# First version of a four-layer conditioned residual stack: polyphase Winograd grouped convolutions, per-sample expert mixes, and a five-engine software pipeline with hand-placed semaphores

A Trainium2 kernel in raw Bass, reviewed for correctness before it was run.

## The reference

~~~python
import numpy as np
import jax
import jax.numpy as jnp
def _softmax(x, axis=-1):
    return jax.nn.softmax(x, axis=axis)
def _gelu(x):
    return jax.nn.gelu(x, approximate=True)
def _silu(x):
    return jax.nn.silu(x)
def _sigmoid(x):
    return jax.nn.sigmoid(x)
def _layernorm(x, axis=-1, eps=1e-05):
    m = jnp.mean(x, axis=axis, keepdims=True)
    v = jnp.var(x, axis=axis, keepdims=True)
    return (x - m) / jnp.sqrt(v + eps)
def _scatter_add(tgt, idx, src, axis=0):
    return tgt.at[idx].add(src)
def _segment_sum(src, seg, n):
    return jax.ops.segment_sum(src, seg, n)
kernel_name = 'mk_cond_resid_d4_seqx_r2_3bbf1d'
def setup_inputs(seed: int=0):
    np.random.seed(seed)
    _w = jnp.asarray
    def _rec_inputs():
        import jax
        import jax.numpy as jnp
        _rk = jax.random.key(seed)
        x = -0.000125 + 0.9999 * jax.random.normal(jax.random.fold_in(_rk, 1), (128, 128, 2048), jnp.float32)
        _lenS = 128 - jax.random.randint(jax.random.fold_in(_rk, 7), (128,), 0, max(1, 128 // 4) + 1, jnp.int32)
        _lenS2 = 128 - jax.random.randint(jax.random.fold_in(_rk, 8), (128,), 0, max(1, 128 // 4) + 1, jnp.int32)
        cond_128 = 0.0061147 + 1.02565 * jax.random.normal(jax.random.fold_in(_rk, 11), (128, 128), jnp.float32)
        fside_S_0 = -0.022604 + 0.987366 * jax.random.normal(jax.random.fold_in(_rk, 12), (128,), jnp.float32)
        return (x, cond_128, fside_S_0)
    x, cond_128, fside_S_0 = _rec_inputs()
    def _L0_cond_setup():
        import jax, jax.numpy as jnp
        import numpy as np
        from jax import lax
        N, C_IN, L = (32, 128, 2048)
        C_OUT, K, GROUPS = (128, 9, 4)
        C_DIM, PAD, STRIDE = (128, 4, 1)
        key = jax.random.key(seed)
        k1, k2, k3, k4, k5 = jax.random.split(key, 5)
        x = jax.random.normal(k1, (N, C_IN, L), dtype=jnp.float32)
        c = jax.random.normal(k2, (N, C_DIM), dtype=jnp.float32)
        weight = jax.random.normal(k3, (C_OUT, C_IN // GROUPS, K), dtype=jnp.float32)
        c_weight = jax.random.normal(k4, (C_OUT, C_DIM), dtype=jnp.float32)
        bias = jax.random.normal(k5, (C_OUT,), dtype=jnp.float32)
        return {'x': x, 'c': c, 'weight': weight, 'c_weight': c_weight, 'bias': bias}
    _L0_cond_all = _L0_cond_setup()
    _L0_cond_in = {k: v for k, v in _L0_cond_all.items() if k in ('weight', 'c_weight')}
    del _L0_cond_all
    def _L1_cond_setup():
        import jax, jax.numpy as jnp
        import numpy as np
        K = 8
        T = 1.0
        D_EMBD = 128
        IN_C = 128
        OUT_C = 128
        BS = 32
        H = 2048
        HID = 128
        key = jax.random.key(seed)
        ks = jax.random.split(key, 10)
        s = lambda fan_in: 1.0 / np.sqrt(fan_in)
        return {'x': jax.random.normal(ks[0], (BS, IN_C, H), dtype=jnp.float32), 'embedding': jax.random.normal(ks[1], (BS, D_EMBD), dtype=jnp.float32), 'W0': jax.random.normal(ks[2], (D_EMBD, HID), dtype=jnp.float32) * s(D_EMBD), 'b0': jnp.zeros((HID,), dtype=jnp.float32), 'W1': jax.random.normal(ks[3], (HID, HID), dtype=jnp.float32) * s(HID), 'b1': jnp.zeros((HID,), dtype=jnp.float32), 'W2': jax.random.normal(ks[4], (HID, K), dtype=jnp.float32) * s(HID), 'b2': jnp.zeros((K,), dtype=jnp.float32), 'weight': jax.random.normal(ks[5], (K, OUT_C, IN_C, 1), dtype=jnp.float32) * s(IN_C), 'bias_k': jax.random.normal(ks[6], (K, OUT_C), dtype=jnp.float32) * 0.1}
    _L1_cond_all = _L1_cond_setup()
    _L1_cond_in = {k: v for k, v in _L1_cond_all.items() if k in ('W0', 'b0', 'W1', 'b1', 'W2', 'b2', 'weight', 'bias_k')}
    del _L1_cond_all
    def _L2_cond_setup():
        import jax, jax.numpy as jnp
        import numpy as np
        from jax import lax
        N, C_IN, L = (32, 128, 2048)
        C_OUT, K, GROUPS = (128, 9, 4)
        C_DIM, PAD, STRIDE = (128, 4, 1)
        key = jax.random.key(seed)
        k1, k2, k3, k4, k5 = jax.random.split(key, 5)
        x = jax.random.normal(k1, (N, C_IN, L), dtype=jnp.float32)
        c = jax.random.normal(k2, (N, C_DIM), dtype=jnp.float32)
        weight = jax.random.normal(k3, (C_OUT, C_IN // GROUPS, K), dtype=jnp.float32)
        c_weight = jax.random.normal(k4, (C_OUT, C_DIM), dtype=jnp.float32)
        bias = jax.random.normal(k5, (C_OUT,), dtype=jnp.float32)
        return {'x': x, 'c': c, 'weight': weight, 'c_weight': c_weight, 'bias': bias}
    _L2_cond_all = _L2_cond_setup()
    _L2_cond_in = {k: v for k, v in _L2_cond_all.items() if k in ('weight', 'c_weight')}
    del _L2_cond_all
    def _L3_cond_setup():
        import jax, jax.numpy as jnp
        import numpy as np
        K = 8
        T = 1.0
        D_EMBD = 128
        IN_C = 128
        OUT_C = 128
        BS = 32
        H = 2048
        HID = 128
        key = jax.random.key(seed)
        ks = jax.random.split(key, 10)
        s = lambda fan_in: 1.0 / np.sqrt(fan_in)
        return {'x': jax.random.normal(ks[0], (BS, IN_C, H), dtype=jnp.float32), 'embedding': jax.random.normal(ks[1], (BS, D_EMBD), dtype=jnp.float32), 'W0': jax.random.normal(ks[2], (D_EMBD, HID), dtype=jnp.float32) * s(D_EMBD), 'b0': jnp.zeros((HID,), dtype=jnp.float32), 'W1': jax.random.normal(ks[3], (HID, HID), dtype=jnp.float32) * s(HID), 'b1': jnp.zeros((HID,), dtype=jnp.float32), 'W2': jax.random.normal(ks[4], (HID, K), dtype=jnp.float32) * s(HID), 'b2': jnp.zeros((K,), dtype=jnp.float32), 'weight': jax.random.normal(ks[5], (K, OUT_C, IN_C, 1), dtype=jnp.float32) * s(IN_C), 'bias_k': jax.random.normal(ks[6], (K, OUT_C), dtype=jnp.float32) * 0.1}
    _L3_cond_all = _L3_cond_setup()
    _L3_cond_in = {k: v for k, v in _L3_cond_all.items() if k in ('W0', 'b0', 'W1', 'b1', 'W2', 'b2', 'weight', 'bias_k')}
    del _L3_cond_all
    return {'x': x, 'cond_128': cond_128, 'fside_S_0': fside_S_0, 'L0_cond_weight': _L0_cond_in['weight'], 'L0_cond_c_weight': _L0_cond_in['c_weight'], 'L1_cond_W0': _L1_cond_in['W0'], 'L1_cond_b0': _L1_cond_in['b0'], 'L1_cond_W1': _L1_cond_in['W1'], 'L1_cond_b1': _L1_cond_in['b1'], 'L1_cond_W2': _L1_cond_in['W2'], 'L1_cond_b2': _L1_cond_in['b2'], 'L1_cond_weight': _L1_cond_in['weight'], 'L1_cond_bias_k': _L1_cond_in['bias_k'], 'L2_cond_weight': _L2_cond_in['weight'], 'L2_cond_c_weight': _L2_cond_in['c_weight'], 'L3_cond_W0': _L3_cond_in['W0'], 'L3_cond_b0': _L3_cond_in['b0'], 'L3_cond_W1': _L3_cond_in['W1'], 'L3_cond_b1': _L3_cond_in['b1'], 'L3_cond_W2': _L3_cond_in['W2'], 'L3_cond_b2': _L3_cond_in['b2'], 'L3_cond_weight': _L3_cond_in['weight'], 'L3_cond_bias_k': _L3_cond_in['bias_k']}
def reference(x, cond_128, fside_S_0, L0_cond_weight, L0_cond_c_weight, L1_cond_W0, L1_cond_b0, L1_cond_W1, L1_cond_b1, L1_cond_W2, L1_cond_b2, L1_cond_weight, L1_cond_bias_k, L2_cond_weight, L2_cond_c_weight, L3_cond_W0, L3_cond_b0, L3_cond_W1, L3_cond_b1, L3_cond_W2, L3_cond_b2, L3_cond_weight, L3_cond_bias_k):
    import jax
    import jax.numpy as jnp
    def _L0_cond_ref(x, c, weight, c_weight, bias):
        import jax, jax.numpy as jnp
        import numpy as np
        from jax import lax
        N, C_IN, L = (32, 128, 2048)
        C_OUT, K, GROUPS = (128, 9, 4)
        C_DIM, PAD, STRIDE = (128, 4, 1)
        out = lax.conv_general_dilated(x, weight, window_strides=(STRIDE,), padding=[(PAD, PAD)], dimension_numbers=('NCH', 'OIH', 'NCH'), feature_group_count=GROUPS)
        ctx = jnp.einsum('nd,od->no', c, c_weight)
        out = out + ctx[:, :, None] + bias[None, :, None]
        return out
    def _L1_cond_ref(x, embedding, W0, b0, W1, b1, W2, b2, weight, bias_k):
        import jax, jax.numpy as jnp
        import numpy as np
        K = 8
        T = 1.0
        D_EMBD = 128
        IN_C = 128
        OUT_C = 128
        BS = 32
        H = 2048
        HID = 128
        h = jax.nn.gelu(embedding @ W0 + b0, approximate=False)
        h = jax.nn.gelu(h @ W1 + b1, approximate=False)
        att = jax.nn.softmax((h @ W2 + b2) / T, axis=-1)
        agg_w = jnp.einsum('bk,koi->boi', att, weight[..., 0])
        agg_b = att @ bias_k
        out = jnp.einsum('boi,bih->boh', agg_w, x) + agg_b[:, :, None]
        return out
    def _L2_cond_ref(x, c, weight, c_weight, bias):
        import jax, jax.numpy as jnp
        import numpy as np
        from jax import lax
        N, C_IN, L = (32, 128, 2048)
        C_OUT, K, GROUPS = (128, 9, 4)
        C_DIM, PAD, STRIDE = (128, 4, 1)
        out = lax.conv_general_dilated(x, weight, window_strides=(STRIDE,), padding=[(PAD, PAD)], dimension_numbers=('NCH', 'OIH', 'NCH'), feature_group_count=GROUPS)
        ctx = jnp.einsum('nd,od->no', c, c_weight)
        out = out + ctx[:, :, None] + bias[None, :, None]
        return out
    def _L3_cond_ref(x, embedding, W0, b0, W1, b1, W2, b2, weight, bias_k):
        import jax, jax.numpy as jnp
        import numpy as np
        K = 8
        T = 1.0
        D_EMBD = 128
        IN_C = 128
        OUT_C = 128
        BS = 32
        H = 2048
        HID = 128
        h = jax.nn.gelu(embedding @ W0 + b0, approximate=False)
        h = jax.nn.gelu(h @ W1 + b1, approximate=False)
        att = jax.nn.softmax((h @ W2 + b2) / T, axis=-1)
        agg_w = jnp.einsum('bk,koi->boi', att, weight[..., 0])
        agg_b = att @ bias_k
        out = jnp.einsum('boi,bih->boh', agg_w, x) + agg_b[:, :, None]
        return out
    x = x + _L0_cond_ref(x, cond_128, L0_cond_weight, L0_cond_c_weight, fside_S_0)
    x = x + _L1_cond_ref(x, cond_128, L1_cond_W0, L1_cond_b0, L1_cond_W1, L1_cond_b1, L1_cond_W2, L1_cond_b2, L1_cond_weight, L1_cond_bias_k)
    x = x + _L2_cond_ref(x, cond_128, L2_cond_weight, L2_cond_c_weight, fside_S_0)
    x = x + _L3_cond_ref(x, cond_128, L3_cond_W0, L3_cond_b0, L3_cond_W1, L3_cond_b1, L3_cond_W2, L3_cond_b2, L3_cond_weight, L3_cond_bias_k)
    return x
_drawn_inputs = setup_inputs
def setup_inputs(seed=0):
    import zlib
    import numpy as np
    out = dict(_drawn_inputs(seed))
    spreads = {'L1_cond_b0': (0.0, 0.611),
     'L1_cond_b1': (0.0, 0.436),
     'L1_cond_b2': (0.0, 0.346),
     'L3_cond_b0': (0.0, 0.53),
     'L3_cond_b1': (0.0, 0.357),
     'L3_cond_b2': (0.0, 0.275)}
    factors = {'L1_cond_bias_k': 35.953, 'L3_cond_bias_k': 64.0}
    for name, (base, spread) in spreads.items():
        noise = np.random.default_rng([zlib.crc32(name.encode()), seed]).standard_normal(out[name].shape)
        drawn = base * np.exp(spread * noise) if base else spread * noise
        out[name] = jnp.asarray(drawn.astype(out[name].dtype))
    for name, factor in factors.items():
        out[name] = (out[name] * factor).astype(out[name].dtype)
    return out
~~~

## The kernel

A first version; none has passed the check yet.

The kernel fuses two grouped 9-tap convolutions and two attention-weighted 1x1 mixes, with every residual folded into the weights. Each convolution is split into four phases so that it becomes a 3-tap F(2,3) Winograd convolution with a contraction of 128. A prologue computes the MLP attention, biases and mixed weights, using the `y`, `dif` and `outb` buffers as scratch. After that, pairs of samples flow through a rolled loop in which the front layers of pair `i` overlap the back layers of pair `i-1`, ordered by counting semaphores.

~~~python
from contextlib import ExitStack
import concourse.bass as bass
from concourse import mybir
F32 = mybir.dt.float32
ALU = mybir.AluOpType
ACT = mybir.ActivationFunctionType
AX = mybir.AxisListType
P = 128
GROUPS = 4
CG = P // GROUPS
PH = 4
HALVES = 2
BANK = 512
PB = 2
KIND_ORDER = (1, 2, 0, 3)
def conditioned_layers(nc, x, emb_t, eye, fside, conv_w, ctx_w, mlp, out):
    B, C, L = x.shape
    S = L // PH
    R = S // 2
    TAPS = conv_w[0].shape[0]
    HALO = TAPS // 2
    PAIRS = B // PB
    EXPERTS = mlp[0]["w2"].shape[1]
    CHUNK = 4 * BANK
    CHUNKS = 2 * P * P // CHUNK
    assert C == P and B == P and S == BANK and PB * R == BANK and TAPS == 2 * PH + 1 and PAIRS > 4
    mix_dram = [nc.dram_tensor(f"mix_dram{m}", (B, P * P), F32).ap() for m in range(2)]
    with ExitStack() as ctx:
        def sb(name, shape):
            return ctx.enter_context(nc.sbuf_tensor(name, shape, F32))
        def sem(name):
            return ctx.enter_context(nc.semaphore(name))
        xin = sb("xin", [P, PB, L])
        xph = [sb(f"xph{v}", [P, GROUPS, PB, S + 2]) for v in range(2)]
        dif = [sb(f"dif{v}", [P, 4, GROUPS, PB, R]) for v in range(2)]
        y = [sb(f"y{v}", [P, PH, PB, S]) for v in range(2)]
        outb = sb("outb", [P, PB, L])
        half = sb("half", [P, 2, 2, BANK])
        mid = sb("mid", [P, 2, 2, BANK])
        wino = [sb(f"wino{v}", [P, 4, GROUPS, PH, CG]) for v in range(2)]
        mixw = [sb(f"mixw{m}", [P, PB, P]) for m in range(2)]
        conv_bias = [sb(f"conv_bias{v}", [P, B]) for v in range(2)]
        mix_bias1 = sb("mix_bias1", [P, GROUPS, B])
        mix_bias3 = sb("mix_bias3", [P, B])
        psum = ctx.enter_context(nc.psum_tensor("psum", [P, HALVES, 4, BANK], F32))
        blocks = [y[v][:].rearrange("p j b s -> p (j b s)")[:, 0:3 * BANK].rearrange(
            "p (m g j o) -> p m g j o", m=3, g=GROUPS, j=PH) for v in range(2)]
        room = [y[v][:].rearrange("p j b s -> p (j b s)")[:, 3 * BANK:] for v in range(2)]
        experts = [dif[v][:].rearrange("p k g b r -> p (k g b r)") for v in range(2)]
        EXP_COLS = experts[0].shape[1]
        stage_out = outb[:]
        used = [0, 0]
        def carve(v, cols):
            used[v] += cols
            return room[v][:, used[v] - cols:used[v]]
        emb_sb = carve(0, B)
        eye_sb = carve(0, P)
        ones = carve(0, P)
        fside_sb = carve(0, 1)
        ctx_sb = [carve(0, P) for _ in range(2)]
        par, hid = [], []
        for m in range(2):
            par.append({"w0": carve(1, P), "w1": carve(1, P), "w2": carve(1, EXPERTS), "b0": carve(1, 1),
                        "b1": carve(1, 1), "b2": carve(1, EXPERTS), "bias_k": carve(1, P)})
            hid.append({"z": carve(0, P), "erf": carve(0, P), "u": carve(0, P), "h": carve(0, P),
                        "h1": carve(1, P), "logit": carve(0, EXPERTS), "nmax": carve(0, 1), "exp": carve(0, EXPERTS),
                        "sum": carve(0, 1), "inv": carve(0, 1), "att": carve(0, EXPERTS), "att_t": carve(1, P)})
        par_loaded = sem("par_loaded")
        taps_loaded = sem("taps_loaded")
        taps_cleared = sem("taps_cleared")
        experts_loaded = [sem(f"experts_loaded{v}") for v in range(2)]
        wino_step = sem("wino_step")
        wino_ready = sem("wino_ready")
        filled = sem("filled")
        mlp_pe = sem("mlp_pe")
        mlp_act = sem("mlp_act")
        mlp_sum = sem("mlp_sum")
        mlp_dve = sem("mlp_dve")
        bias_pe = sem("bias_pe")
        bias_ready = sem("bias_ready")
        agg_pe = sem("agg_pe")
        agg_act = sem("agg_act")
        agg_dve = sem("agg_dve")
        agg_stored = sem("agg_stored")
        x_loaded = sem("x_loaded")
        phased_act = sem("phased_act")
        phased_dve = sem("phased_dve")
        dif0_ready = sem("dif0_ready")
        dif2_ready = sem("dif2_ready")
        kind_done = sem("kind_done")
        half_ready = sem("half_ready")
        mid_ready = sem("mid_ready")
        y_ready = sem("y_ready")
        mix1_loaded = sem("mix1_loaded")
        mix3_loaded = sem("mix3_loaded")
        mix1_done = sem("mix1_done")
        xph1_ready = sem("xph1_ready")
        mix3_done = sem("mix3_done")
        out_ready = sem("out_ready")
        out_stored = sem("out_stored")
        def stage0(i, j):
            return j if isinstance(i, int) and i == 0 else 8 * i - 4 + j
        def stage2(n, j):
            return 8 * n + 8 + j - (4 if isinstance(n, int) and n == PAIRS - 1 else 0)
        def pipeline(eng, step):
            step(0)
            step(1)
            with eng.Fori(2, PAIRS - 2) as i:
                step(i)
            step(PAIRS - 2)
            step(PAIRS - 1)
            step(PAIRS)
        def is_front(i):
            return not (isinstance(i, int) and i >= PAIRS)
        def is_back(i):
            return not (isinstance(i, int) and i < 1)
        def has(i, ahead):
            return not (isinstance(i, int) and i + ahead >= PAIRS)
        COPIES = [(p, g) for p in range(PH) for g in range(GROUPS)]
        ACT_COPIES, DVE_COPIES = COPIES[:8], COPIES[8:]
        def column(table, b):
            return table[:, b:b + 1] if isinstance(b, int) else table[:, bass.ds(b, 1)]
        def phase_copy(p, g):
            dst = xph[0][CG * p:CG * (p + 1), g, :, 1:S + 1]
            src = xin[CG * g:CG * (g + 1), :, p:p + PH * (S - 1) + 1:PH]
            return dst, src
        block = ctx.enter_context(nc.Block())
        @block.sync
        def _(sp):
            for v in range(2):
                sp.wait_ge(taps_cleared, v + 1)
                for p in range(PH):
                    for j in range(PH):
                        for m in range(3):
                            k = PH * (m - 1) + p - j + HALO
                            if 0 <= k < TAPS:
                                sp.dma_start(blocks[v][CG * p:CG * (p + 1), m, :, j, :],
                                             conv_w[v][k]).then_inc(taps_loaded, 16)
            def load_x(n):
                if not (isinstance(n, int) and n == 0):
                    sp.wait_ge(phased_act, n)
                    sp.wait_ge(phased_dve, n)
                for b in range(PB):
                    sp.dma_start(xin[:, b, :], x[PB * n + b]).then_inc(x_loaded, 16)
            def load_mix(m, n):
                if not (isinstance(n, int) and n == 0):
                    if m == 0:
                        sp.wait_ge(mix1_done, PB * GROUPS * n)
                    else:
                        sp.wait_ge(mix3_done, PB * n)
                for b in range(PB):
                    src = mix_dram[m].rearrange("b (i o) -> b i o", i=P)
                    sp.dma_start(mixw[m][:, b, :], src[PB * n + b]).then_inc((mix1_loaded, mix3_loaded)[m], 16)
            load_x(0)
            for chunk in range(CHUNKS):
                sp.wait_ge(agg_act, chunk + 1)
                sp.wait_ge(agg_dve, chunk + 1)
                m, at = divmod(chunk * CHUNK, P * P)
                sp.dma_start(mix_dram[m][:, at:at + CHUNK], stage_out[:, chunk % 2, :]).then_inc(agg_stored, 16)
            load_x(1)
            sp.wait_ge(agg_stored, 16 * CHUNKS)
            load_mix(0, 0)
            load_mix(1, 0)
            def step(i):
                if has(i, 2):
                    load_x(i + 2)
                if has(i, 1):
                    load_mix(0, i + 1)
                if is_back(i):
                    for b in range(PB):
                        sp.wait_ge(out_ready, PB * (i - 1) + b + 1)
                        sp.dma_start(out[PB * (i - 1) + b], outb[:, b, :]).then_inc(out_stored, 16)
                    if has(i, 0):
                        load_mix(1, i)
            pipeline(sp, step)
            sp.wait_ge(out_stored, 16 * B)
        @block.gpsimd
        def _(pool):
            pool.dma_start(emb_sb, emb_t).then_inc(par_loaded, 16)
            pool.dma_start(eye_sb, eye).then_inc(par_loaded, 16)
            for m in range(2):
                for name in ("w0", "w1", "w2", "b0", "b1"):
                    pool.dma_start(par[m][name], mlp[m][name]).then_inc(par_loaded, 16)
                pool.dma_start(par[m]["b2"][0:1, :], mlp[m]["b2"]).then_inc(par_loaded, 16)
                pool.dma_start(par[m]["bias_k"][0:EXPERTS, :], mlp[m]["bias_k"]).then_inc(par_loaded, 16)
            pool.dma_start(fside_sb, fside).then_inc(par_loaded, 16)
            for v in range(2):
                pool.dma_start(ctx_sb[v], ctx_w[v]).then_inc(par_loaded, 16)
            lot = 0
            for m in range(2):
                for at in range(0, P * P, EXP_COLS):
                    v = lot % 2
                    if lot >= 2:
                        pool.wait_ge(agg_pe, (lot - 1) * EXP_COLS // CHUNK)
                    pool.dma_start(experts[v][0:EXPERTS, :],
                                   mlp[m]["experts"][:, at:at + EXP_COLS]).then_inc(experts_loaded[v], 16)
                    pool.dma_start(experts[v][EXPERTS:EXPERTS + 1, :],
                                   eye.rearrange("(a i) o -> a (i o)", a=1)[:, at:at + EXP_COLS]
                                   ).then_inc(experts_loaded[v], 16)
                    lot += 1
            def middle(stage, j):
                pool.wait_ge(half_ready, stage + 1)
                if not (isinstance(stage, int) and stage < 2):
                    pool.wait_ge(y_ready, stage - 1)
                h1, h2 = half[:, j % 2, 0, :], half[:, j % 2, 1, :]
                pool.tensor_tensor(mid[:, j % 2, 0, :], h1, h2, ALU.add).then_inc(mid_ready, 1)
                pool.tensor_tensor(mid[:, j % 2, 1, :], h1, h2, ALU.subtract).then_inc(mid_ready, 1)
            def step(i):
                if is_front(i):
                    for j in range(PH):
                        middle(stage0(i, j), j)
                if is_back(i):
                    for j in range(PH):
                        middle(stage2(i - 1, j), j)
            pipeline(pool, step)
        PAR_LOADS = 16 * (2 + 2 * 7 + 3)
        @block.tensor
        def _(pe):
            pe.wait_ge(par_loaded, PAR_LOADS)
            pe.wait_ge(filled, 1)
            for m in range(2):
                pe.matmul(psum[:, m, 0, 0:B], par[m]["w0"], emb_sb, start=True, stop=True).then_inc(mlp_pe, 1)
            for m in range(2):
                pe.wait_ge(mlp_dve, 1 + m)
                pe.matmul(psum[:, m, 1, 0:B], par[m]["w1"], hid[m]["h"], start=True, stop=True).then_inc(mlp_pe, 1)
            for m in range(2):
                pe.wait_ge(mlp_dve, 3 + m)
                pe.matmul(psum[:, m, 2, 0:EXPERTS], hid[m]["h1"], par[m]["w2"], start=True, stop=False)
                pe.matmul(psum[:, m, 2, 0:EXPERTS], ones[0:1, 0:B], par[m]["b2"][0:1, :], start=False,
                          stop=True).then_inc(mlp_pe, 1)
            for m in range(2):
                pe.wait_ge(mlp_dve, 5 + m)
                pe.transpose(psum[0:EXPERTS, m, 3, 0:B], hid[m]["att"], eye_sb).then_inc(mlp_pe, 1)
            for v in range(2):
                pe.matmul(psum[:, v, 0, 0:B], ctx_sb[v], emb_sb, start=True, stop=True).then_inc(bias_pe, 1)
            pe.wait_ge(mlp_dve, 8)
            pe.matmul(psum[:, 0, 2, 0:B], par[1]["bias_k"][0:EXPERTS, :], hid[1]["att_t"][0:EXPERTS, :],
                      start=True, stop=True).then_inc(bias_pe, 1)
            for j in range(PH):
                for g in range(GROUPS):
                    mm = pe.matmul(psum[CG * j:CG * (j + 1), 1, 2, B * g:B * (g + 1)],
                                   par[0]["bias_k"][0:EXPERTS, CG * g:CG * (g + 1)],
                                   hid[0]["att_t"][0:EXPERTS, :], start=True, stop=True)
            mm.then_inc(bias_pe, 1)
            pe.wait_ge(bias_ready, 4)
            chunk = 0
            for m in range(2):
                for at in range(0, P * P, EXP_COLS):
                    lot = m * (P * P // EXP_COLS) + at // EXP_COLS
                    pe.wait_ge(experts_loaded[lot % 2], 32 * (lot // 2 + 1))
                    for c in range(0, EXP_COLS, CHUNK):
                        if chunk >= 2:
                            pe.wait_ge(agg_act, chunk - 1)
                            pe.wait_ge(agg_dve, chunk - 1)
                        for k in range(4):
                            mm = pe.matmul(psum[:, chunk % 2, k, :], hid[m]["att_t"][0:EXPERTS + 1, :],
                                           experts[lot % 2][0:EXPERTS + 1, c + k * BANK:c + (k + 1) * BANK],
                                           start=True, stop=True)
                        mm.then_inc(agg_pe, 1)
                        chunk += 1
            pe.wait_ge(agg_act, CHUNKS)
            pe.wait_ge(agg_dve, CHUNKS)
            pe.wait_ge(wino_ready, 2)
            def conv(v, j, free):
                for pos, kind in enumerate(KIND_ORDER):
                    free(pos)
                    for g in range(GROUPS):
                        mm = pe.matmul(psum[CG * g:CG * (g + 1), j % 2, kind, :], wino[v][:, kind, g, j, :],
                                       dif[v][:, kind, g, :, :].rearrange("p b r -> p (b r)"),
                                       start=True, stop=True)
                    mm.then_inc(kind_done, 1)
            def mix1(i, b):
                for g in range(GROUPS):
                    for j in range(PH):
                        mm = pe.matmul(psum[CG * j:CG * (j + 1), b, g, :], mixw[0][:, b, CG * g:CG * (g + 1)],
                                       y[0][:, j, b, :], start=True, stop=True)
                    mm.then_inc(mix1_done, 1)
            def mix3(n, b):
                for j in range(PH):
                    mm = pe.matmul(psum[:, b, j, :], mixw[1][:, b, :], y[1][:, j, b, :], start=True, stop=True)
                mm.then_inc(mix3_done, 1)
            def step(i):
                first = isinstance(i, int) and i == 0
                second = isinstance(i, int) and i == 1
                def conv_free(stage):
                    def free(pos):
                        if pos == 0:
                            pe.wait_ge(half_ready, stage - 1)
                        if pos == 2:
                            pe.wait_ge(y_ready, stage - 1)
                    return free
                if is_front(i):
                    for j in range(PH):
                        def free(pos, j=j):
                            if j == 0:
                                pe.wait_ge(dif0_ready, 4 * i + pos + 1)
                            if j < 2 and pos == 0 and not first:
                                if second:
                                    pe.wait_ge(xph1_ready, GROUPS * (j + 1))
                                else:
                                    pe.wait_ge(out_ready, PB * (i - 2) + j + 1)
                            if j >= 2:
                                conv_free(stage0(i, j))(pos)
                        conv(0, j, free)
                if is_back(i):
                    for j in range(PH):
                        def free(pos, j=j):
                            if j == 0:
                                pe.wait_ge(dif2_ready, 4 * (i - 1) + pos + 1)
                            if j >= 2:
                                conv_free(stage2(i - 1, j))(pos)
                            elif is_front(i):
                                conv_free(stage2(i - 1, j))(pos)
                            elif pos == 0:
                                pe.wait_ge(out_ready, PB * (i - 2) + j + 1)
                        conv(1, j, free)
                if is_front(i):
                    pe.wait_ge(y_ready, stage0(i, PH - 1) + 1)
                    pe.wait_ge(mix1_loaded, 16 * PB * (i + 1))
                    for b in range(PB):
                        if is_back(i):
                            pe.wait_ge(y_ready, stage2(i - 1, 2 + b) + 1)
                        mix1(i, b)
                if is_back(i):
                    pe.wait_ge(y_ready, stage2(i - 1, PH - 1) + 1)
                    pe.wait_ge(mix3_loaded, 16 * PB * i)
                    for b in range(PB):
                        if is_front(i):
                            pe.wait_ge(xph1_ready, PB * GROUPS * i + GROUPS * (b + 1))
                        mix3(i - 1, b)
            pipeline(pe, step)
        @block.scalar
        def _(act):
            act.wait_ge(par_loaded, PAR_LOADS)
            for m in range(2):
                act.wait_ge(mlp_sum, 1 + m)
                nc.scalar.activation(hid[m]["erf"], hid[m]["z"], ACT.Erf, scale=2.0 ** -0.5).then_inc(mlp_act, 1)
            for m in range(2):
                act.wait_ge(mlp_sum, 3 + m)
                nc.scalar.activation(hid[m]["erf"], hid[m]["z"], ACT.Erf, scale=2.0 ** -0.5).then_inc(mlp_act, 1)
            for m in range(2):
                act.wait_ge(mlp_sum, 5 + m)
                nc.scalar.activation(hid[m]["exp"], psum[:, m, 2, 0:EXPERTS], ACT.Exp, bias=hid[m]["nmax"],
                                     accum_out=hid[m]["sum"]).then_inc(mlp_act, 1)
            for chunk in range(CHUNKS):
                act.wait_ge(agg_pe, chunk + 1)
                if chunk >= 2:
                    act.wait_ge(agg_stored, 16 * (chunk - 1))
                nc.scalar.copy(stage_out[:, chunk % 2, 0:2 * BANK].rearrange("p (k n) -> p k n", k=2),
                               psum[:, chunk % 2, 0:2, :]).then_inc(agg_act, 1)
            def copy_lot(n, lot):
                if lot == 0:
                    act.wait_ge(x_loaded, 16 * PB * (n + 1))
                    if not (isinstance(n, int) and n == 0):
                        act.wait_ge(dif0_ready, 4 * n)
                size = len(ACT_COPIES) // PH
                for p, g in ACT_COPIES[lot * size:(lot + 1) * size]:
                    dst, src = phase_copy(p, g)
                    c = nc.scalar.copy(dst, src)
                if lot == PH - 1:
                    c.then_inc(phased_act, 1)
            def halves(v, n, stage, j):
                act.wait_ge(kind_done, 4 * stage + 1)
                if not (isinstance(stage, int) and stage < 2):
                    act.wait_ge(mid_ready, 2 * (stage - 1))
                for b in range(PB):
                    nc.scalar.activation(half[:, j % 2, 0, b * R:(b + 1) * R], psum[:, j % 2, 1, b * R:(b + 1) * R],
                                         ACT.Identity, bias=column(conv_bias[v][:], PB * n + b))
                act.wait_ge(kind_done, 4 * stage + 2)
                nc.scalar.copy(half[:, j % 2, 1, :], psum[:, j % 2, 2, :]).then_inc(half_ready, 1)
            act.wait_ge(bias_ready, 4)
            act.wait_ge(filled, 2)
            for lot in range(PH):
                copy_lot(0, lot)
            def step(i):
                if is_front(i):
                    for j in range(PH):
                        halves(0, i, stage0(i, j), j)
                        if has(i, 1):
                            copy_lot(i + 1, j)
                if is_back(i):
                    for j in range(PH):
                        halves(1, i - 1, stage2(i - 1, j), j)
                if is_front(i):
                    if is_back(i):
                        act.wait_ge(dif2_ready, 4 * i)
                    for b in range(PB):
                        for g in range(GROUPS):
                            act.wait_ge(mix1_done, PB * GROUPS * i + GROUPS * b + g + 1)
                            nc.scalar.activation(xph[1][:, g, b, 1:S + 1], psum[:, b, g, :], ACT.Identity,
                                                 bias=column(mix_bias1[:, g, :], PB * i + b)
                                                 ).then_inc(xph1_ready, 1)
                if is_back(i):
                    for b in range(PB):
                        act.wait_ge(mix3_done, PB * (i - 1) + b + 1)
                        if not (isinstance(i, int) and i == 1):
                            act.wait_ge(out_stored, 16 * (PB * (i - 2) + b + 1))
                        nc.scalar.activation(outb[:, b, :].rearrange("p (s j) -> p j s", j=PH), psum[:, b, :, :],
                                             ACT.Identity, bias=column(mix_bias3[:], PB * (i - 1) + b)
                                             ).then_inc(out_ready, 1)
            pipeline(act, step)
        @block.vector
        def _(dve):
            chain = [0]
            def link(ins):
                chain[0] += 1
                ins.then_inc(wino_step, 1)
                dve.wait_ge(wino_step, chain[0])
            for v in range(2):
                nc.vector.memset(blocks[v].rearrange("p m g j o -> p (m g j o)"), 0.0).then_inc(taps_cleared, 1)
            nc.vector.memset(ones, 1.0)
            for m in range(2):
                last = nc.vector.memset(hid[m]["att_t"][0:EXPERTS + 1, :], 1.0)
            last.then_inc(filled, 1)
            for v in range(2):
                edge = xph[v][:].rearrange("p g b s -> p (g b) s")
                nc.vector.memset(edge[:, :, 0:1], 0.0)
                last = nc.vector.memset(edge[:, :, S + 1:S + 2], 0.0)
            last.then_inc(filled, 1)
            dve.wait_ge(filled, 2)
            dve.wait_ge(par_loaded, PAR_LOADS)
            for layer, (bias, hout) in enumerate((("b0", "h"), ("b1", "h1"))):
                for m in range(2):
                    dve.wait_ge(mlp_pe, 2 * layer + m + 1)
                    nc.vector.tensor_scalar(hid[m]["z"], psum[:, m, layer, 0:B], par[m][bias], None,
                                            ALU.add).then_inc(mlp_sum, 1)
                for m in range(2):
                    dve.wait_ge(mlp_act, 2 * layer + m + 1)
                    link(nc.vector.scalar_tensor_tensor(out=hid[m]["u"], in0=hid[m]["erf"], scalar=1.0,
                                                        in1=hid[m]["z"], op0=ALU.add, op1=ALU.mult))
                    nc.vector.tensor_scalar(hid[m][hout], hid[m]["u"], 0.5, None, ALU.mult).then_inc(mlp_dve, 1)
            for m in range(2):
                dve.wait_ge(mlp_pe, 5 + m)
                nc.vector.tensor_reduce(hid[m]["nmax"], psum[:, m, 2, 0:EXPERTS], AX.X, ALU.max,
                                        negate=True).then_inc(mlp_sum, 1)
            for m in range(2):
                dve.wait_ge(mlp_act, 5 + m)
                link(nc.vector.reciprocal(hid[m]["inv"], hid[m]["sum"]))
                nc.vector.tensor_scalar(hid[m]["att"], hid[m]["exp"], hid[m]["inv"], None,
                                        ALU.mult).then_inc(mlp_dve, 1)
            for m in range(2):
                dve.wait_ge(mlp_pe, 7 + m)
                nc.vector.tensor_copy(hid[m]["att_t"][0:EXPERTS, :],
                                      psum[0:EXPERTS, m, 3, 0:B]).then_inc(mlp_dve, 1)
            for v in range(2):
                dve.wait_ge(bias_pe, v + 1)
                nc.vector.tensor_scalar(conv_bias[v][:], psum[:, v, 0, 0:B], fside_sb, None,
                                        ALU.add).then_inc(bias_ready, 1)
            dve.wait_ge(bias_pe, 3)
            nc.vector.tensor_copy(mix_bias3[:], psum[:, 0, 2, 0:B]).then_inc(bias_ready, 1)
            dve.wait_ge(bias_pe, 4)
            nc.vector.tensor_copy(mix_bias1[:].rearrange("p g b -> p (g b)"), psum[:, 1, 2, :]
                                  ).then_inc(bias_ready, 1)
            for chunk in range(CHUNKS):
                dve.wait_ge(agg_pe, chunk + 1)
                if chunk >= 2:
                    dve.wait_ge(agg_stored, 16 * (chunk - 1))
                nc.vector.tensor_copy(stage_out[:, chunk % 2, 2 * BANK:4 * BANK].rearrange("p (k n) -> p k n", k=2),
                                      psum[:, chunk % 2, 2:4, :]).then_inc(agg_dve, 1)
            taps_each = sum(0 <= PH * (m - 1) + p - j + HALO < TAPS
                            for p in range(PH) for j in range(PH) for m in range(3))
            for v in range(2):
                dve.wait_ge(taps_loaded, 16 * taps_each * 2)
                before, here, after = (blocks[v][:, m].rearrange("p g j o -> p g (j o)") for m in range(3))
                w = [wino[v][:, k].rearrange("p g j o -> p g (j o)") for k in range(4)]
                for g in range(GROUPS):
                    link(nc.vector.tensor_tensor(here[:, g], here[:, g], eye_sb, ALU.add))
                link(nc.vector.tensor_copy(w[0], before))
                link(nc.vector.tensor_copy(w[3], after))
                link(nc.vector.tensor_tensor(before, before, after, ALU.add))
                link(nc.vector.tensor_tensor(w[1], before, here, ALU.add))
                link(nc.vector.tensor_tensor(w[2], before, here, ALU.subtract))
                link(nc.vector.tensor_scalar(w[1], w[1], 0.5, None, ALU.mult))
                nc.vector.tensor_scalar(w[2], w[2], 0.5, None, ALU.mult).then_inc(wino_ready, 1)
            def copy_in(n):
                dve.wait_ge(x_loaded, 16 * PB * (n + 1))
                for p, g in DVE_COPIES:
                    dst, src = phase_copy(p, g)
                    c = nc.vector.tensor_copy(dst, src)
                c.then_inc(phased_dve, 1)
            def sums(v, kind, ready):
                a = xph[v][:].rearrange("p g b s -> p (g b) s")
                d = [a[:, :, q:q + 2 * R - 1:2] for q in range(4)]
                in0, in1, op = {0: (d[0], d[2], ALU.subtract), 1: (d[1], d[2], ALU.add),
                                2: (d[2], d[1], ALU.subtract), 3: (d[1], d[3], ALU.subtract)}[kind]
                nc.vector.tensor_tensor(dif[v][:, kind].rearrange("p g b r -> p (g b) r"), in0, in1,
                                        op).then_inc(ready, 1)
            def outputs(v, stage, j):
                o = y[v][:, j]
                dve.wait_ge(kind_done, 4 * stage + 3)
                dve.wait_ge(mid_ready, 2 * stage + 1)
                nc.vector.tensor_tensor(o[:, :, 0:S:2], psum[:, j % 2, 0, :].rearrange("p (b r) -> p b r", b=PB),
                                        mid[:, j % 2, 0, :].rearrange("p (b r) -> p b r", b=PB), ALU.add)
                dve.wait_ge(kind_done, 4 * stage + 4)
                dve.wait_ge(mid_ready, 2 * stage + 2)
                nc.vector.tensor_tensor(o[:, :, 1:S:2], mid[:, j % 2, 1, :].rearrange("p (b r) -> p b r", b=PB),
                                        psum[:, j % 2, 3, :].rearrange("p (b r) -> p b r", b=PB),
                                        ALU.subtract).then_inc(y_ready, 1)
            copy_in(0)
            dve.wait_ge(phased_act, 1)
            dve.wait_ge(phased_dve, 1)
            dve.wait_ge(agg_pe, CHUNKS)
            for kind in KIND_ORDER:
                sums(0, kind, dif0_ready)
            dve.wait_ge(dif0_ready, 4)
            copy_in(1)
            def step(i):
                if is_front(i):
                    for j in range(PH):
                        if is_back(i):
                            if j == 0:
                                dve.wait_ge(xph1_ready, PB * GROUPS * i)
                            sums(1, KIND_ORDER[j], dif2_ready)
                        if j == 0 and is_back(i):
                            dve.wait_ge(mix1_done, PB * GROUPS * i)
                        outputs(0, stage0(i, j), j)
                else:
                    dve.wait_ge(xph1_ready, PB * GROUPS * i)
                    for kind in KIND_ORDER:
                        sums(1, kind, dif2_ready)
                for j in range(PH):
                    if has(i, 1):
                        if j == 0:
                            dve.wait_ge(phased_act, i + 2)
                            dve.wait_ge(phased_dve, i + 2)
                            dve.wait_ge(kind_done, 4 * stage0(i, PH - 1) + 4)
                        sums(0, KIND_ORDER[j], dif0_ready)
                    if is_back(i):
                        if j == 0 and not (isinstance(i, int) and i == 1):
                            dve.wait_ge(mix3_done, PB * (i - 1))
                        outputs(1, stage2(i - 1, j), j)
                if has(i, 2):
                    dve.wait_ge(dif0_ready, 4 * (i + 2))
                    copy_in(i + 2)
            pipeline(dve, step)
def kernel(x, cond_128, fside_S_0, L0_cond_weight, L0_cond_c_weight, L1_cond_W0, L1_cond_b0, L1_cond_W1, L1_cond_b1,
           L1_cond_W2, L1_cond_b2, L1_cond_weight, L1_cond_bias_k, L2_cond_weight, L2_cond_c_weight, L3_cond_W0,
           L3_cond_b0, L3_cond_W1, L3_cond_b1, L3_cond_W2, L3_cond_b2, L3_cond_weight, L3_cond_bias_k):
    import numpy as np
    import concourse.bacc as bacc
    from concourse.bass_utils import run_bass_kernel_spmd
    nc = bacc.Bacc("TRN2", target_bir_lowering=False, num_devices=1)
    arrays = {}
    def give(name, a):
        a = np.ascontiguousarray(a)
        arrays[name] = a
        return nc.dram_tensor(name, a.shape, mybir.dt.from_np(a.dtype), kind="ExternalInput").ap()
    def taps(w):
        w = np.asarray(w)
        o, c, k = w.shape
        return w.reshape(o // c, c, c, k).transpose(3, 2, 0, 1)
    def experts(w):
        w = np.asarray(w)
        return w[..., 0].transpose(0, 2, 1).reshape(w.shape[0], -1)
    def col(a):
        return np.asarray(a).reshape(-1, 1)
    def row(a):
        return np.asarray(a).reshape(1, -1)
    x = np.asarray(x)
    args = {
        "x": give("x", x),
        "emb_t": give("emb_t", np.asarray(cond_128).T),
        "eye": give("eye", np.eye(x.shape[1], dtype=np.float32)),
        "fside": give("fside", col(fside_S_0)),
        "conv_w": [give("conv_w0", taps(L0_cond_weight)), give("conv_w2", taps(L2_cond_weight))],
        "ctx_w": [give("ctx_w0", np.asarray(L0_cond_c_weight).T), give("ctx_w2", np.asarray(L2_cond_c_weight).T)],
        "mlp": [
            {"w0": give("w0_1", L1_cond_W0), "b0": give("b0_1", col(L1_cond_b0)), "w1": give("w1_1", L1_cond_W1),
             "b1": give("b1_1", col(L1_cond_b1)), "w2": give("w2_1", L1_cond_W2), "b2": give("b2_1", row(L1_cond_b2)),
             "experts": give("experts_1", experts(L1_cond_weight)), "bias_k": give("bias_k_1", L1_cond_bias_k)},
            {"w0": give("w0_3", L3_cond_W0), "b0": give("b0_3", col(L3_cond_b0)), "w1": give("w1_3", L3_cond_W1),
             "b1": give("b1_3", col(L3_cond_b1)), "w2": give("w2_3", L3_cond_W2), "b2": give("b2_3", row(L3_cond_b2)),
             "experts": give("experts_3", experts(L3_cond_weight)), "bias_k": give("bias_k_3", L3_cond_bias_k)},
        ],
        "out": nc.dram_tensor("out", x.shape, F32, kind="ExternalOutput").ap(),
    }
    conditioned_layers(nc, **args)
    r = run_bass_kernel_spmd(nc, [arrays], core_ids=[0])
    return r.results[0]["out"]
~~~

## The check

The check is the build for the chip, then a run in the instruction-level simulator with its race detector on. The run must end, and the outputs must be finite and agree with the reference within bounds. The ways it can end:

A. it passes
B. a data race: two accesses to the same memory (SBUF, PSUM or DRAM) that nothing orders, a PSUM bank conflict among them
C. a semaphore race: a wait that different increments can meet, or an increment or clear that is not ordered with a wait and can change what the wait sees
D. deadlock or hang: instructions wait on each other for ever, whether the build finds the cycle, the simulator stops, or the run times out
E. NaN or inf turns up in an output or on the way
F. wrong values: finite, but they differ from the reference by more than the check allows
G. a read of memory that was never written or still holds another tile's data, or an access out of bounds
H. the build refuses the kernel: no space, an operand or instruction that the hardware rules do not allow, or a check of the builder such as low-precision accumulation
I. the chip stops the program with an error

## The review, before the run

**DMA completion counts (riskiest).** Most DMA waits ask for every transfer that can be outstanding.
- `par_loaded` is 19 loads, 304. `taps_loaded` is 36 per layer, 1152 in all.
- `x_loaded` waits for 32(n+1), and the next load waits on both phased counters first.
- `mix1_loaded` and `mix3_loaded` are gated the same way by `mix1_done` and `mix3_done`.
- `experts_loaded` has one semaphore per slot, and lots 2 and 3 wait for `agg_pe` 4 and 8.

Two store semaphores do not follow this rule.

`agg_stored` is shared by both halves of `stage_out`. At chunk 2, ACT and DVE execute `wait_ge(agg_stored, 16 * (chunk - 1))`, that is 16, to learn that store 0 has left slot 0. SP issues store 1 as soon as `agg_act` and `agg_dve` reach 2, with no wait on store 0. Both stores can be in flight, and either one's increments can meet 16. Each store moves 1 MiB, so overlap is likely. The same holds for every later chunk.

`out_stored` repeats the pattern. For b=0, ACT waits for `16 * (PB * (i - 2) + b + 1)`, while SP has already been free to issue both stores of pair i-2. Store b=1 can supply the count meant for store b=0, after which ACT overwrites `outb[:, 0, :]`.

The Trainium skill, "DMA: Bandwidth & Descriptors", says completion is not FIFO per issuing engine and asks for one semaphore per in-flight slot. Nothing in the code orders the two stores. The one escape is a checker that treats transfers of one queue as completing in order.

**PSUM.** All eight banks are used.
- Convolution stage s reuses its half after `half_ready >= s-1` for kinds 1 and 2, and after `y_ready >= s-1` for kinds 0 and 3.
- `mix1` waits for `stage2(i - 1, 2 + b) + 1`; `mix3` waits for `xph1_ready`; the next front convolution waits for `out_ready`, or for `xph1_ready` at i=1.
- During aggregation ACT reads banks 0–1 and DVE banks 2–3 of a half.
- No two engines share a bank unordered. Every group that needs a clear has `start=True`.

**Stage counts.** Stages run 0–3, 4–7, 8–11, and so on to 508–511, consecutive through the peeled tail. Stage parity equals j parity. `kind_done` ends at 2048 and `mid_ready` at 1024. The waits match.

**SBUF reuse.**
- `dif[0]`: rewritten after `kind_done` of stage0(i,3). `dif[1]`: DVE has already waited for the last kind of the earlier stage2.
- `xph[0]`: guarded by `dif0_ready`. `xph[1]`: guarded by `dif2_ready >= 4*i`.
- `y[0]`, `y[1]`: guarded by `mix1_done` and `mix3_done`.
- `half`, `mid`: guarded by `mid_ready` and `y_ready`.
- Prologue scratch inside `y` and `dif` is dead before its first overwrite. `outb` scratch is covered by `agg_stored` 256, then the mix loads, then PE.

**Same-engine chains.** The GELU, reciprocal and Winograd read-after-write steps go through `link`. `copy_in` to `sums` goes through `phased_dve`.

**Deadlock.** SP in step i needs ACT's front work and DVE's `copy_in(i + 1)`, then `mix1(i)`, `mix3(i-1)` and the outputs; these last three run in that order elsewhere. No cycle was found.

**Shapes and space.** SBUF totals 202,368 bytes per partition, under about 208 KiB. The carved columns are 1719 and 1316 of 2560. The phase slice ends at 2048 and the difference slices at 514. No DVE operation takes two PSUM inputs.

**Values.** `k = 4m + p - j`, the F(2,3) transforms, the identity on the centre block, the ninth expert row of ones times `eye`, and the bias layouts all agree with the reference. Padding columns and row 8 of `att_t` are set by memset.

**Least trusted place:** the waits on `agg_stored` in the prologue, reached before `out_stored`.

A 0.22, B 0.10, C 0.52, D 0.03, E 0.01, F 0.03, G 0.02, H 0.06, I 0.01

Forecast: C

## The result

The version failed with a semaphore race.

~~~text
SemaphoreRace: DVE (I-2454) waits for semaphore $117 agg_stored >= 16, which can be met by SP (I-130) (incremented it to 16) and also by SP (I-133) (incremented it to 32): on hardware the wait may pass after either.
~~~

## The repair

A later version passed the same check. Against the failing version:

~~~diff
--- before.py
+++ after.py
@@ -12,6 +12,7 @@
 HALVES = 2
 BANK = 512
 PB = 2
+CONV_BIAS, MIX1_BIAS, MIX3_BIAS, BIASES = (0, 1), 2, 6, 7
 KIND_ORDER = (1, 2, 0, 3)
 def conditioned_layers(nc, x, emb_t, eye, fside, conv_w, ctx_w, mlp, out):
     B, C, L = x.shape
@@ -39,9 +40,8 @@
         mid = sb("mid", [P, 2, 2, BANK])
         wino = [sb(f"wino{v}", [P, 4, GROUPS, PH, CG]) for v in range(2)]
         mixw = [sb(f"mixw{m}", [P, PB, P]) for m in range(2)]
-        conv_bias = [sb(f"conv_bias{v}", [P, B]) for v in range(2)]
-        mix_bias1 = sb("mix_bias1", [P, GROUPS, B])
-        mix_bias3 = sb("mix_bias3", [P, B])
+        bias_table = sb("bias_table", [P, B, BIASES])
+        bias_now = sb("bias_now", [P, 2, PB, BIASES])
         psum = ctx.enter_context(nc.psum_tensor("psum", [P, HALVES, 4, BANK], F32))
         blocks = [y[v][:].rearrange("p j b s -> p (j b s)")[:, 0:3 * BANK].rearrange(
             "p (m g j o) -> p m g j o", m=3, g=GROUPS, j=PH) for v in range(2)]
@@ -62,7 +62,7 @@
         for m in range(2):
             par.append({"w0": carve(1, P), "w1": carve(1, P), "w2": carve(1, EXPERTS), "b0": carve(1, 1),
                         "b1": carve(1, 1), "b2": carve(1, EXPERTS), "bias_k": carve(1, P)})
-            hid.append({"z": carve(0, P), "erf": carve(0, P), "u": carve(0, P), "h": carve(0, P),
+            hid.append({"h": carve(0, P),
                         "h1": carve(1, P), "logit": carve(0, EXPERTS), "nmax": carve(0, 1), "exp": carve(0, EXPERTS),
                         "sum": carve(0, 1), "inv": carve(0, 1), "att": carve(0, EXPERTS), "att_t": carve(1, P)})
         par_loaded = sem("par_loaded")
@@ -74,14 +74,15 @@
         filled = sem("filled")
         mlp_pe = sem("mlp_pe")
         mlp_act = sem("mlp_act")
-        mlp_sum = sem("mlp_sum")
+        max_ready = sem("max_ready")
         mlp_dve = sem("mlp_dve")
         bias_pe = sem("bias_pe")
         bias_ready = sem("bias_ready")
         agg_pe = sem("agg_pe")
         agg_act = sem("agg_act")
         agg_dve = sem("agg_dve")
-        agg_stored = sem("agg_stored")
+        agg_stored = [sem(f"agg_stored{v}") for v in range(2)]
+        bias_picked = sem("bias_picked")
         x_loaded = sem("x_loaded")
         phased_act = sem("phased_act")
         phased_dve = sem("phased_dve")
@@ -97,7 +98,7 @@
         xph1_ready = sem("xph1_ready")
         mix3_done = sem("mix3_done")
         out_ready = sem("out_ready")
-        out_stored = sem("out_stored")
+        out_stored = [sem(f"out_stored{b}") for b in range(PB)]
         def stage0(i, j):
             return j if isinstance(i, int) and i == 0 else 8 * i - 4 + j
         def stage2(n, j):
@@ -118,8 +119,6 @@
             return not (isinstance(i, int) and i + ahead >= PAIRS)
         COPIES = [(p, g) for p in range(PH) for g in range(GROUPS)]
         ACT_COPIES, DVE_COPIES = COPIES[:8], COPIES[8:]
-        def column(table, b):
-            return table[:, b:b + 1] if isinstance(b, int) else table[:, bass.ds(b, 1)]
         def phase_copy(p, g):
             dst = xph[0][CG * p:CG * (p + 1), g, :, 1:S + 1]
             src = xin[CG * g:CG * (g + 1), :, p:p + PH * (S - 1) + 1:PH]
@@ -156,9 +155,10 @@
                 sp.wait_ge(agg_act, chunk + 1)
                 sp.wait_ge(agg_dve, chunk + 1)
                 m, at = divmod(chunk * CHUNK, P * P)
-                sp.dma_start(mix_dram[m][:, at:at + CHUNK], stage_out[:, chunk % 2, :]).then_inc(agg_stored, 16)
+                sp.dma_start(mix_dram[m][:, at:at + CHUNK], stage_out[:, chunk % 2, :]).then_inc(agg_stored[chunk % 2], 16)
             load_x(1)
-            sp.wait_ge(agg_stored, 16 * CHUNKS)
+            for v in range(2):
+                sp.wait_ge(agg_stored[v], 16 * CHUNKS // 2)
             load_mix(0, 0)
             load_mix(1, 0)
             def step(i):
@@ -169,11 +169,12 @@
                 if is_back(i):
                     for b in range(PB):
                         sp.wait_ge(out_ready, PB * (i - 1) + b + 1)
-                        sp.dma_start(out[PB * (i - 1) + b], outb[:, b, :]).then_inc(out_stored, 16)
+                        sp.dma_start(out[PB * (i - 1) + b], outb[:, b, :]).then_inc(out_stored[b], 16)
                     if has(i, 0):
                         load_mix(1, i)
             pipeline(sp, step)
-            sp.wait_ge(out_stored, 16 * B)
+            for b in range(PB):
+                sp.wait_ge(out_stored[b], 16 * PAIRS)
         @block.gpsimd
         def _(pool):
             pool.dma_start(emb_sb, emb_t).then_inc(par_loaded, 16)
@@ -221,19 +222,19 @@
             for m in range(2):
                 pe.matmul(psum[:, m, 0, 0:B], par[m]["w0"], emb_sb, start=True, stop=True).then_inc(mlp_pe, 1)
             for m in range(2):
-                pe.wait_ge(mlp_dve, 1 + m)
+                pe.wait_ge(mlp_act, 1 + m)
                 pe.matmul(psum[:, m, 1, 0:B], par[m]["w1"], hid[m]["h"], start=True, stop=True).then_inc(mlp_pe, 1)
             for m in range(2):
-                pe.wait_ge(mlp_dve, 3 + m)
+                pe.wait_ge(mlp_act, 3 + m)
                 pe.matmul(psum[:, m, 2, 0:EXPERTS], hid[m]["h1"], par[m]["w2"], start=True, stop=False)
                 pe.matmul(psum[:, m, 2, 0:EXPERTS], ones[0:1, 0:B], par[m]["b2"][0:1, :], start=False,
                           stop=True).then_inc(mlp_pe, 1)
             for m in range(2):
-                pe.wait_ge(mlp_dve, 5 + m)
+                pe.wait_ge(mlp_dve, 1 + m)
                 pe.transpose(psum[0:EXPERTS, m, 3, 0:B], hid[m]["att"], eye_sb).then_inc(mlp_pe, 1)
             for v in range(2):
                 pe.matmul(psum[:, v, 0, 0:B], ctx_sb[v], emb_sb, start=True, stop=True).then_inc(bias_pe, 1)
-            pe.wait_ge(mlp_dve, 8)
+            pe.wait_ge(mlp_dve, 4)
             pe.matmul(psum[:, 0, 2, 0:B], par[1]["bias_k"][0:EXPERTS, :], hid[1]["att_t"][0:EXPERTS, :],
                       start=True, stop=True).then_inc(bias_pe, 1)
             for j in range(PH):
@@ -332,20 +333,19 @@
         @block.scalar
         def _(act):
             act.wait_ge(par_loaded, PAR_LOADS)
-            for m in range(2):
-                act.wait_ge(mlp_sum, 1 + m)
-                nc.scalar.activation(hid[m]["erf"], hid[m]["z"], ACT.Erf, scale=2.0 ** -0.5).then_inc(mlp_act, 1)
-            for m in range(2):
-                act.wait_ge(mlp_sum, 3 + m)
-                nc.scalar.activation(hid[m]["erf"], hid[m]["z"], ACT.Erf, scale=2.0 ** -0.5).then_inc(mlp_act, 1)
-            for m in range(2):
-                act.wait_ge(mlp_sum, 5 + m)
+            for layer, (bias, hout) in enumerate((("b0", "h"), ("b1", "h1"))):
+                for m in range(2):
+                    act.wait_ge(mlp_pe, 2 * layer + m + 1)
+                    nc.scalar.activation(hid[m][hout], psum[:, m, layer, 0:B], ACT.Gelu,
+                                         bias=par[m][bias]).then_inc(mlp_act, 1)
+            for m in range(2):
+                act.wait_ge(max_ready, 1 + m)
                 nc.scalar.activation(hid[m]["exp"], psum[:, m, 2, 0:EXPERTS], ACT.Exp, bias=hid[m]["nmax"],
                                      accum_out=hid[m]["sum"]).then_inc(mlp_act, 1)
             for chunk in range(CHUNKS):
                 act.wait_ge(agg_pe, chunk + 1)
                 if chunk >= 2:
-                    act.wait_ge(agg_stored, 16 * (chunk - 1))
+                    act.wait_ge(agg_stored[chunk % 2], 16 * (chunk // 2))
                 nc.scalar.copy(stage_out[:, chunk % 2, 0:2 * BANK].rearrange("p (k n) -> p k n", k=2),
                                psum[:, chunk % 2, 0:2, :]).then_inc(agg_act, 1)
             def copy_lot(n, lot):
@@ -359,28 +359,41 @@
                     c = nc.scalar.copy(dst, src)
                 if lot == PH - 1:
                     c.then_inc(phased_act, 1)
-            def halves(v, n, stage, j):
+            def halves(v, stage, j):
                 act.wait_ge(kind_done, 4 * stage + 1)
                 if not (isinstance(stage, int) and stage < 2):
                     act.wait_ge(mid_ready, 2 * (stage - 1))
                 for b in range(PB):
                     nc.scalar.activation(half[:, j % 2, 0, b * R:(b + 1) * R], psum[:, j % 2, 1, b * R:(b + 1) * R],
-                                         ACT.Identity, bias=column(conv_bias[v][:], PB * n + b))
+                                         ACT.Identity, bias=bias_now[:, v, b, CONV_BIAS[v]:CONV_BIAS[v] + 1])
                 act.wait_ge(kind_done, 4 * stage + 2)
                 nc.scalar.copy(half[:, j % 2, 1, :], psum[:, j % 2, 2, :]).then_inc(half_ready, 1)
             act.wait_ge(bias_ready, 4)
             act.wait_ge(filled, 2)
             for lot in range(PH):
                 copy_lot(0, lot)
+            def pick_biases(i):
+                if is_back(i):
+                    act.wait_ge(xph1_ready, PB * GROUPS * i)
+                if not (isinstance(i, int) and i <= 1):
+                    act.wait_ge(out_ready, PB * (i - 1))
+                act.wait_ge(bias_ready, 4)
+                for back in range(2):
+                    if is_back(i) if back else is_front(i):
+                        nc.scalar.copy(bias_now[:, back], bias_table[:, bass.ds(PB * (i - back), PB), :]
+                                       ).then_inc(bias_picked, 1)
+                act.wait_ge(bias_picked, 1 if isinstance(i, int) and i == 0 else
+                            2 * i + (0 if isinstance(i, int) and i == PAIRS else 1))
             def step(i):
+                pick_biases(i)
                 if is_front(i):
                     for j in range(PH):
-                        halves(0, i, stage0(i, j), j)
+                        halves(0, stage0(i, j), j)
                         if has(i, 1):
                             copy_lot(i + 1, j)
                 if is_back(i):
                     for j in range(PH):
-                        halves(1, i - 1, stage2(i - 1, j), j)
+                        halves(1, stage2(i - 1, j), j)
                 if is_front(i):
                     if is_back(i):
                         act.wait_ge(dif2_ready, 4 * i)
@@ -388,15 +401,15 @@
                         for g in range(GROUPS):
                             act.wait_ge(mix1_done, PB * GROUPS * i + GROUPS * b + g + 1)
                             nc.scalar.activation(xph[1][:, g, b, 1:S + 1], psum[:, b, g, :], ACT.Identity,
-                                                 bias=column(mix_bias1[:, g, :], PB * i + b)
+                                                 bias=bias_now[:, 0, b, MIX1_BIAS + g:MIX1_BIAS + g + 1]
                                                  ).then_inc(xph1_ready, 1)
                 if is_back(i):
                     for b in range(PB):
                         act.wait_ge(mix3_done, PB * (i - 1) + b + 1)
                         if not (isinstance(i, int) and i == 1):
-                            act.wait_ge(out_stored, 16 * (PB * (i - 2) + b + 1))
+                            act.wait_ge(out_stored[b], 16 * (i - 1))
                         nc.scalar.activation(outb[:, b, :].rearrange("p (s j) -> p j s", j=PH), psum[:, b, :, :],
-                                             ACT.Identity, bias=column(mix_bias3[:], PB * (i - 1) + b)
+                                             ACT.Identity, bias=bias_now[:, 1, b, MIX3_BIAS:MIX3_BIAS + 1]
                                              ).then_inc(out_ready, 1)
             pipeline(act, step)
         @block.vector
@@ -418,21 +431,10 @@
                 last = nc.vector.memset(edge[:, :, S + 1:S + 2], 0.0)
             last.then_inc(filled, 1)
             dve.wait_ge(filled, 2)
-            dve.wait_ge(par_loaded, PAR_LOADS)
-            for layer, (bias, hout) in enumerate((("b0", "h"), ("b1", "h1"))):
-                for m in range(2):
-                    dve.wait_ge(mlp_pe, 2 * layer + m + 1)
-                    nc.vector.tensor_scalar(hid[m]["z"], psum[:, m, layer, 0:B], par[m][bias], None,
-                                            ALU.add).then_inc(mlp_sum, 1)
-                for m in range(2):
-                    dve.wait_ge(mlp_act, 2 * layer + m + 1)
-                    link(nc.vector.scalar_tensor_tensor(out=hid[m]["u"], in0=hid[m]["erf"], scalar=1.0,
-                                                        in1=hid[m]["z"], op0=ALU.add, op1=ALU.mult))
-                    nc.vector.tensor_scalar(hid[m][hout], hid[m]["u"], 0.5, None, ALU.mult).then_inc(mlp_dve, 1)
             for m in range(2):
                 dve.wait_ge(mlp_pe, 5 + m)
                 nc.vector.tensor_reduce(hid[m]["nmax"], psum[:, m, 2, 0:EXPERTS], AX.X, ALU.max,
-                                        negate=True).then_inc(mlp_sum, 1)
+                                        negate=True).then_inc(max_ready, 1)
             for m in range(2):
                 dve.wait_ge(mlp_act, 5 + m)
                 link(nc.vector.reciprocal(hid[m]["inv"], hid[m]["sum"]))
@@ -444,17 +446,18 @@
                                       psum[0:EXPERTS, m, 3, 0:B]).then_inc(mlp_dve, 1)
             for v in range(2):
                 dve.wait_ge(bias_pe, v + 1)
-                nc.vector.tensor_scalar(conv_bias[v][:], psum[:, v, 0, 0:B], fside_sb, None,
+                nc.vector.tensor_scalar(bias_table[:, :, CONV_BIAS[v]], psum[:, v, 0, 0:B], fside_sb, None,
                                         ALU.add).then_inc(bias_ready, 1)
             dve.wait_ge(bias_pe, 3)
-            nc.vector.tensor_copy(mix_bias3[:], psum[:, 0, 2, 0:B]).then_inc(bias_ready, 1)
+            nc.vector.tensor_copy(bias_table[:, :, MIX3_BIAS], psum[:, 0, 2, 0:B]).then_inc(bias_ready, 1)
             dve.wait_ge(bias_pe, 4)
-            nc.vector.tensor_copy(mix_bias1[:].rearrange("p g b -> p (g b)"), psum[:, 1, 2, :]
-                                  ).then_inc(bias_ready, 1)
+            nc.vector.tensor_copy(
+                bias_table[:, :, MIX1_BIAS:MIX1_BIAS + GROUPS].rearrange("p b g -> p g b"),
+                psum[:, 1, 2, :].rearrange("p (g b) -> p g b", g=GROUPS)).then_inc(bias_ready, 1)
             for chunk in range(CHUNKS):
                 dve.wait_ge(agg_pe, chunk + 1)
                 if chunk >= 2:
-                    dve.wait_ge(agg_stored, 16 * (chunk - 1))
+                    dve.wait_ge(agg_stored[chunk % 2], 16 * (chunk // 2))
                 nc.vector.tensor_copy(stage_out[:, chunk % 2, 2 * BANK:4 * BANK].rearrange("p (k n) -> p k n", k=2),
                                       psum[:, chunk % 2, 2:4, :]).then_inc(agg_dve, 1)
             taps_each = sum(0 <= PH * (m - 1) + p - j + HALO < TAPS
~~~

## Why

**The fault.** One semaphore, `agg_stored`, counts the stores out of both halves of `stage_out`. SP issues each store with `.then_inc(agg_stored, 16)`. ACT and DVE each wait before they write a half again:

`dve.wait_ge(agg_stored, 16 * (chunk - 1))`

The value 16 occurs only at chunk 2, where the wait must show that store 0 has finished with slot 0.

**Order of events.**
1. PE, ACT and DVE finish chunk 0, and SP issues store 0.
2. They finish chunk 1, which needs no store wait because of `if chunk >= 2`. This raises `agg_act` and `agg_dve` to 2.
3. SP's two waits for chunk 1 are now met, so it issues store 1. It has not waited for store 0: SP's only wait on `agg_stored` is `sp.wait_ge(agg_stored, 16 * CHUNKS)`, after the loop.
4. DVE reaches chunk 2 and waits for 16 while both stores may be in flight.

Each store adds 16. In the simulated order the first takes the semaphore to 16 and the second to 32, which are I-130 and I-133 in the message. Nothing makes store 0 finish before store 1 starts to add its increments, so increments of either store can go to satisfy the wait. Both stores are issued by SP, and the detector does not accept that as an ordering of their increments.

Later chunks have the same shape. At chunk c, store c-1 may be in flight while the wait asks only for the count of stores 0 to c-2. ACT's wait is written the same way.

**What the repair does.** `agg_stored` becomes a list of two semaphores, one per slot. The store uses `.then_inc(agg_stored[chunk % 2], 16)`, and both waiters use `wait_ge(agg_stored[chunk % 2], 16 * (chunk // 2))`.

At chunk 2 this asks slot 0's semaphore for 16, and only store 0 can have raised it. Store 2, the next on that semaphore, needs `agg_act` and `agg_dve` at 3, and those counts come after ACT's and DVE's own waits at chunk 2. At most one store per semaphore is outstanding at a wait, so the full count identifies that store. This is a cure: the wait now proves that the slot is free.

The closing waits become `16 * CHUNKS // 2`, or 128, on each semaphore, because CHUNKS is 16 and each slot gets eight stores. The old total of 256 was already sound, since it asked for every store issued.

**`out_stored`.** The repair splits it per sample of the pair, for the same reason. At i = 2, b = 0 the old wait asked for 16 after both stores of pair 0 could have been issued. The new wait, `16 * (i - 1)` on `out_stored[b]`, counts only that half's earlier stores. The message stopped at `agg_stored`; whether the old `out_stored` would have been reported next is not run.

**Unrelated changes.** These lines do not touch the two store semaphores:
- `bias_table`, `bias_now` and `pick_biases`
- `ACT.Gelu` in place of the `Erf` chain
- `max_ready` in place of `mlp_sum`, and PE's `mlp_dve` waits, renumbered or moved to `mlp_act`
- the dropped `par_loaded` wait on DVE

The evidence does not settle whether any of them was needed for another failure behind this one. A version with only the semaphore split is not run.

## On a chip

It could also do harm on a chip. The Trainium skill, "DMA: Bandwidth & Descriptors", describes two DMAs in flight on one semaphore, where the later one's early engine completions fill the count, and reports stale data from this on trn2. Here, by the code, a wait passed early lets ACT or DVE overwrite a half that store 0 is still reading, so later mix weights could land in the columns of an earlier chunk; this kernel on a chip is not run.

## The review in hindsight

The review forecast C and named the wait that the tool reported. The deciding step was to ask, at chunk 2, which stores SP could already have issued. It found that "SP issues store 1 as soon as `agg_act` and `agg_dve` reach 2, with no wait on store 0", and concluded that "either one's increments can meet 16".

It also separated safe counters from unsafe ones by a single test: whether the wait asks for every transfer that can be outstanding. `x_loaded`, `taps_loaded` and the mix loads pass that test. They are unchanged in the version that passed.

It placed `agg_stored` before `out_stored` in order of execution, which agrees with the first report. Its claim about `out_stored` matches the repair but was not itself reported by the tool. It left open an escape in which the checker treats one queue as completing in order; the message closes that escape. No real flaw shows.

## What to carry to other kernels

For every wait on a DMA semaphore, list the transfers that may have been issued by the time the wait passes. If the awaited count is less than their total, and the later transfer was not itself held until the earlier one had completed, the later transfer can supply part of the count, even when the same engine issued both. Give each slot of a double buffer its own semaphore, and check that the next transfer on that semaphore cannot be issued until the waiter has passed. A wait for the total of every transfer that can have been issued before it passes may keep a shared semaphore.
